# A change to a kernel

A Trainium2 kernel in Tile. Each change is traced through the code before it is run; then its result is given, and at the end why.

## The inputs

From the reference program:

~~~python
kernel_name = 'mk_adj_preln_d2_adj_256_8f8e17'
def setup_inputs(seed: int = 0):
    np.random.seed(seed)
    _w = jnp.asarray
    def _rec_inputs():
        import jax
        import jax.numpy as jnp
        _gk = jax.random.key(seed)
        x = -0.0005207 + 1.001 * jax.random.normal(jax.random.fold_in(_gk, 1), (8, 2048, 256), jnp.float32)
        _w = (1.0 + jnp.arange(2048, dtype=jnp.float32)) ** -0.5
        _w = _w / _w.mean()
        _pij = jnp.clip(0.0078125 * _w[:, None] * _w[None, :], 0.0, 1.0)
        _a = jax.random.uniform(jax.random.fold_in(_gk, 2), (2048, 2048)) < _pij
        adj = _a.astype(jnp.int32)
        return x, adj
    x, adj = _rec_inputs()
    def _L0_gnn_setup():
        import jax, jax.numpy as jnp
        import numpy as np
        import math
        CHUNK = 256
        NUM_HEADS = 4
        EPS = 1e-05
        key = jax.random.key(seed)
        ks = jax.random.split(key, 12)
        B, N, F = (4, 2048, 256)
        x = jax.random.normal(ks[0], (B, N, F), dtype=jnp.float32)
        adj_matrix = jax.random.randint(ks[1], (N, N), 0, 2, dtype=jnp.int32)
        s = 1.0 / math.sqrt(F)
        Wq = jax.random.normal(ks[2], (F, F), dtype=jnp.float32) * s
        bq = jnp.zeros((F,), dtype=jnp.float32)
        Wk = jax.random.normal(ks[3], (F, F), dtype=jnp.float32) * s
        bk = jnp.zeros((F,), dtype=jnp.float32)
        Wv = jax.random.normal(ks[4], (F, F), dtype=jnp.float32) * s
        bv = jnp.zeros((F,), dtype=jnp.float32)
        Wo = jax.random.normal(ks[5], (F, F), dtype=jnp.float32) * s
        bo = jnp.zeros((F,), dtype=jnp.float32)
        gamma = jnp.ones((F,), dtype=jnp.float32)
        beta = jnp.zeros((F,), dtype=jnp.float32)
        return {'x': x, 'adj_matrix': adj_matrix, 'Wq': Wq, 'bq': bq, 'Wk': Wk, 'bk': bk, 'Wv': Wv, 'bv': bv, 'Wo': Wo, 'bo': bo, 'gamma': gamma, 'beta': beta}
    _L0_gnn_all = _L0_gnn_setup()
    _L0_gnn_in = {k: v for k, v in _L0_gnn_all.items() if k in ('Wq', 'bq', 'Wk', 'bk', 'Wv', 'bv', 'Wo', 'bo', 'gamma', 'beta', )}
    del _L0_gnn_all
    def _L1_gnn_setup():
        import jax, jax.numpy as jnp
        import numpy as np
        IN_F = 256
        OUT_F = 256
        ALPHA = 0.01
        NEG_INF = -1000000000.0
        key = jax.random.key(seed)
        k_inp, k_adj, k_W, k_a = jax.random.split(key, 4)
        inp = jax.random.normal(k_inp, (8, 2048, IN_F), dtype=jnp.float32)
        adj = jax.random.randint(k_adj, (2048, 2048), 0, 2, dtype=jnp.int32)
        gain = 1.414
        lim_W = gain * np.sqrt(6.0 / (IN_F + OUT_F))
        W = jax.random.uniform(k_W, (IN_F, OUT_F), minval=-lim_W, maxval=lim_W, dtype=jnp.float32)
        lim_a = gain * np.sqrt(6.0 / (2 * OUT_F + 1))
        a = jax.random.uniform(k_a, (2 * OUT_F, 1), minval=-lim_a, maxval=lim_a, dtype=jnp.float32)
        return {'inp': inp, 'adj': adj, 'W': W, 'a': a}
    _L1_gnn_all = _L1_gnn_setup()
    _L1_gnn_in = {k: v for k, v in _L1_gnn_all.items() if k in ('W', 'a', )}
    del _L1_gnn_all
    return {
        "x": x,
        "adj": adj,
        "L0_gnn_Wq": _L0_gnn_in["Wq"],
        "L0_gnn_bq": _L0_gnn_in["bq"],
        "L0_gnn_Wk": _L0_gnn_in["Wk"],
        "L0_gnn_bk": _L0_gnn_in["bk"],
        "L0_gnn_Wv": _L0_gnn_in["Wv"],
        "L0_gnn_bv": _L0_gnn_in["bv"],
        "L0_gnn_Wo": _L0_gnn_in["Wo"],
        "L0_gnn_bo": _L0_gnn_in["bo"],
        "L0_gnn_gamma": _L0_gnn_in["gamma"],
        "L0_gnn_beta": _L0_gnn_in["beta"],
        "L1_gnn_W": _L1_gnn_in["W"],
        "L1_gnn_a": _L1_gnn_in["a"],
    }
~~~

## The kernel

This version passes the check below. Parts that the changes do not touch are left out, as marked.

~~~python
from contextlib import ExitStack
import concourse.bass as bass
import concourse.tile as tile
from concourse import mybir
from concourse.masks import make_identity
from concourse._compat import with_exitstack
F32 = mybir.dt.float32
BF16 = mybir.dt.bfloat16
I32 = mybir.dt.int32
I8 = mybir.dt.int8
AF = mybir.ActivationFunctionType
ALU = mybir.AluOpType
AX = mybir.AxisListType
PSUM = bass.MemoryType.PSUM
P = 128
EPS = 1e-5
HEADS = 4
CHUNK = 256
CLIP = 10.0
SLOPE = 0.01
SHIFT = 30.0
@with_exitstack
# ... lines 23 to 40 left out
):
    nc = tc.nc
    B, N, F = x.shape
    FC = F // P
    DH = F // HEADS
    Q = P // 4
    NP = HEADS // 2
    NT = N // P
    NB = 512
    TB = NB // P
    NNB = N // NB
    NCH = N // CHUNK
    KT = CHUNK // P
    SC = float(DH) ** 0.5
    assert F == 256 and DH == 64 and N % NB == 0 and KT == 2
    const = ctx.enter_context(tc.tile_pool(name="const", bufs=1))
    xpool = ctx.enter_context(tc.tile_pool(name="xpool", bufs=2))
    small = ctx.enter_context(tc.tile_pool(name="small", bufs=4))
    ps = ctx.enter_context(tc.tile_pool(name="ps", bufs=2, space=PSUM))
    def ps_s():
        return ps.tile([P, 2, 512], F32, tag="s", name="ps_s")
    def ps_n():
        return ps.tile([P, 512], F32, tag="n", name="ps_n")
    def ps_t():
        return ps.tile([P, 512], F32, tag="t", name="ps_t")
    turn_about = [False, 0]
    def ps_m():
        if turn_about[0]:
            turn_about[1] += 1
            if turn_about[1] % 2:
                return ps_n()
        return ps_t()
    def ps_h():
        return ps_s()[:, 0, :]
    nc.scalar.preload_act_table_set("natural_log_exp_and_others")
    work = ctx.enter_context(tc.tile_pool(name="work", bufs=2, reuse_waits="tile"))
    ident = const.tile([P, P], F32, name="ident")
    make_identity(nc, ident)
    ident_b = const.tile([P, P], BF16, name="ident_b")
    nc.vector.tensor_copy(ident_b, ident)
    eps = const.tile([P, 1], F32, name="eps")
    nc.gpsimd.memset(eps, EPS)
    negshift = const.tile([P, 1], F32, name="negshift")
    nc.gpsimd.memset(negshift, -SHIFT)
    ones = const.tile([P, Q], F32, name="ones")
    nc.gpsimd.memset(ones, 1.0)
    wqT = const.tile([P, FC, F], F32, name="wqT")
    wkT = const.tile([P, FC, F], F32, name="wkT")
    wvT = const.tile([P, FC, F], F32, name="wvT")
    woT = const.tile([P, FC, F], F32, name="woT")
    w1s = const.tile([P, FC, F + 2], F32, name="w1s")
    kept = ctx.enter_context(tc.tile_pool(name="kept", bufs=1, space=bass.MemoryType.DRAM))
    bound_d = [kept.tile([P, NT, NB], I8, name=f"bound_d{nb}") for nb in range(NNB)]
    bounds, bounds1 = {}, {}
    def bound_tile():
        return xpool.tile([P, NT, NB], I8, tag="bound", name="bound", bufs=2)
    def fetch_bounds(nb):
        t = bound_tile()
        nc.sync.dma_start(t, bound_d[nb])
        return t
    def store_bounds(nb):
        nc.sync.dma_start(bound_d[nb], bounds[nb])
    lone = const.tile([P, NT], F32, name="lone")
    missing = const.tile([P, NT, 2], F32, name="missing")
    g = const.tile([P, NT, F + 1], F32, name="g")
    nc.gpsimd.memset(g[:, :, F:F + 1], 1.0)
    def row(src):
        return bass.AP(tensor=src.tensor, offset=src.offset, ap=[[0, P], [1, F]])
    def row_bcast(src, name):
        t = const.tile([P, F], F32, name=name)
        nc.sync.dma_start(t, row(src))
        return t
    def column(src, name):
        t = const.tile([P, FC], F32, name=name)
        nc.sync.dma_start(t, src.rearrange("(c p) -> p c", p=P))
        return t
    def load_x(b, nb, tag, bufs):
        t = xpool.tile([P, TB, F], F32, tag=tag, name=tag, bufs=bufs)
        nc.sync.dma_start(t, x[b, nb * NB:(nb + 1) * NB, :].rearrange("(t p) f -> p t f", p=P))
        return t
    def hn_tile(name="hn"):
        return work.tile([P, 2, F], F32, tag="hn", name=name, bufs=5)
    def first(piece):
        piece.kind = "first"
        return piece
    def pe(piece):
        piece.kind = "pe"
        return piece
    def load_weight(w):
        raw = hn_tile("raw")
        nc.sync.dma_start(raw, w.rearrange("(c p) f -> p c f", p=P))
        return raw
# ... lines 133 to 141 left out
    def turn_weight(raw, wT):
        pt = ps_m()
        for di in range(FC):
            for do in range(FC):
                k = di * FC + do
                nc.tensor.transpose(pt[:, k * P:(k + 1) * P], raw[:, do, di * P:(di + 1) * P], ident)
        nc.vector.tensor_copy(wT.rearrange("p c f -> p (c f)"), pt)
    HALF = N // 2
    def load_rows(t, half):
        rows = xpool.tile([P, HALF], I32, tag="x", name="rows", bufs=NNB)
        nc.sync.dma_start(rows, adj[t * P:(t + 1) * P, half * HALF:(half + 1) * HALF])
        return rows
    def missing_of(rows, t, half):
        z = work.tile([P, HALF], BF16, tag="hn", name="z", bufs=5)
        nc.vector.tensor_scalar(
            z, rows, 0.0, 0.0, op0=ALU.is_equal, op1=ALU.add, accum_out=missing[:, t, half:half + 1]
        )
        return z
    def turn_missing(z):
        pt = ps.tile([P, 8, P], BF16, tag="t", name="ps_z")
        for k in range(8):
            nc.tensor.transpose(pt[:, k, :], z[:, k * P:(k + 1) * P], ident_b)
        return pt
    def keep_bounds(pt, t, half):
        nc.scalar.activation(
            bounds[t // TB][:, half * 8:(half + 1) * 8, (t % TB) * P:(t % TB + 1) * P], pt, AF.Copy,
            scale=-2.0 * CLIP * SC, bias=CLIP * SC,
        )
    def find_lone():
        nc.vector.tensor_reduce(lone, missing, AX.X, ALU.add)
        nc.vector.tensor_scalar(lone, lone, float(N), None, op0=ALU.is_equal)
    def adjacency(nb):
        got = {}
        parts = [(nb * TB + i, half) for i in range(TB) for half in range(2)]
        def load(i):
            got[i] = load_rows(*parts[i])
        def find(i):
            got[i] = missing_of(got[i], *parts[i])
        def turn(i):
            got[i] = turn_missing(got[i])
        def keep(i):
            if i == 0:
                bounds[nb] = bound_tile()
            keep_bounds(got.pop(i), *parts[i])
        loads = [-3, -2, 1, 2, 5, 6, 9, 10]
        finds = [0, 1, 2, 3, 8, 9, 10, 11]
        turns = [2, 2, 4, 4, 10, 10, 12, 12]
        todo = {}
        for i, (l, f, t) in enumerate(zip(loads, finds, turns)):
            todo.setdefault(l, []).append(lambda i=i: load(i))
            todo.setdefault(f, []).append(lambda i=i: find(i))
            todo.setdefault(t, []).append(pe(lambda i=i: turn(i)))
            todo.setdefault(t + 1, []).append(first(lambda i=i: keep(i)))
        todo.setdefault(17, []).append(lambda: store_bounds(nb))
        return todo
    def norm_stats(t4, mv, tiles):
        for t in tiles:
            stats = small.tile([P, 6], F32, tag="stats", name="stats")
            nc.vector.bn_stats(stats, t4[:, t, :])
            nc.vector.bn_aggr(mv[:, t, :], stats)
    def norm_power(mv, rn):
        nc.scalar.activation(rn[:, 0, :], mv[:, :, 1], AF.Ln, bias=eps)
        nc.scalar.activation(rn[:, 0, :], rn[:, 0, :], AF.Exp, scale=-0.5)
        nc.scalar.activation(rn[:, 1, :], rn[:, 0, :], AF.Copy, scale=-1.0)
    def norm_shift(engine, mv, rn):
        engine.tensor_tensor(rn[:, 1, :], rn[:, 1, :], mv[:, :, 0], op=ALU.mult)
    def norm_tiles(tag, bufs):
        mv = small.tile([P, TB, 2], F32, tag="mv", name="mv")
        rn = small.tile([P, 2, TB], F32, tag=tag, name=tag, bufs=bufs)
        return mv, rn
    def normed(t4, rn, t2):
        hn = hn_tile()
# ... lines 214 to 220 left out
        pt = ps_m()
# ... lines 222 to 224 left out
    class Projection:
        def __init__(self, b):
            self.b = b
            self.q = self.k = self.v = None
            self.adder = nc.vector
            self.x, self.mv, self.rn, self.hns, self.hT, self.pt = ({} for _ in range(6))
        def load(self, nb):
            self.x[nb] = load_x(self.b, nb, "xp", 2)
        def stats(self, nb, tiles):
            if tiles[0] == 0:
                self.mv[nb], self.rn[nb] = norm_tiles("krn", 2 * NNB)
            norm_stats(self.x[nb], self.mv[nb], tiles)
        def power(self, nb):
            norm_power(self.mv[nb], self.rn[nb])
        def shift(self, nb):
            norm_shift(self.adder, self.mv[nb], self.rn[nb])
        def norm(self, nb, t2):
            self.hns.setdefault(nb, []).append(normed(self.x[nb], self.rn[nb], t2))
        def turn(self, nb, c):
            self.put(nb, c)
            self.take(nb, c)
        def put(self, nb, c):
            if c == 0:
                self.hT[nb] = work.tile([P, FC, NB], F32, tag="hT", name="hT")
            self.pt[c] = transposed(self.hns[nb], c)
        def take(self, nb, c):
            if c == 0:
                nc.vector.tensor_copy(self.hT[nb][:, 0, :], self.pt.pop(c))
            else:
                nc.scalar.activation(self.hT[nb][:, 1, :], self.pt.pop(c), AF.Copy)
        def tiles(self):
            self.q = [work.tile([P, N], F32, tag=f"q{i}", name=f"q{i}", bufs=1) for i in range(NP)]
            self.k = [work.tile([P, N], F32, tag=f"k{i}", name=f"k{i}", bufs=1) for i in range(NP)]
        def qk(self, nb, part=None, bank=ps_m):
            cols = slice(nb * NB, (nb + 1) * NB)
            for i, (w, b_c, dst) in enumerate(((wqT, bq_c, self.q), (wkT, bk_c, self.k))):
                for do in range(FC) if part in (None, i) else ():
                    pp = bank()
                    for di in range(FC):
                        nc.tensor.matmul(
                            pp, w[:, di, do * P:(do + 1) * P], self.hT[nb][:, di, :],
                            start=di == 0, stop=di == FC - 1,
                        )
                    nc.scalar.activation(dst[do][:, cols], pp, AF.Identity, bias=b_c[:, do:do + 1])
        def values(self, nb):
            if self.v is None:
                self.v = work.tile([P, NT, F], F32, tag="v", name="v", bufs=1)
            for t2 in range(TB // 2):
                pp = ps_m()
                for i in range(2):
                    t = 2 * t2 + i
                    for di in range(FC):
                        nc.tensor.matmul(
                            pp[:, i * F:(i + 1) * F], self.hT[nb][:, di, t * P:(t + 1) * P], wvT[:, di, :],
                            start=di == 0, stop=di == FC - 1,
                        )
                t0 = nb * TB + 2 * t2
                nc.vector.tensor_tensor(
                    self.v[:, t0:t0 + 2, :], pp.rearrange("p (i f) -> p i f", i=2),
                    bv_r[:, None, :].to_broadcast([P, 2, F]), op=ALU.add,
                )
    SYNC = mybir.DependencyInfo(mybir.DependencyClass.Sync, mybir.DependencyReason.DATA)
    def fence(before, after):
        nop = nc.sync.nop()
        for x in before:
            tc.add_manual_dep(nop.ins, x.ins.name, SYNC, reason="both write one bank of PSUM")
        for x in after:
            tc.add_manual_dep(x.ins, nop.ins.name, SYNC, reason="both write one bank of PSUM")
    class Attention:
        STEPS = [(nb, j) for nb in range(NNB) for j in range(NCH)]
        ORDER = [(0, 1), (0, 0), (1, 1), (1, 0)]
        def __init__(self, proj):
            self.q, self.k, self.v = proj.q, proj.k, proj.v
            self.before, self.rest = {}, ()
            self.s, self.e, self.both, self.num, self.total, self.rz, self.prod, self.ctxT = ({} for _ in range(8))
        def logits(self, n, o, kt):
            nb, j = self.STEPS[n]
            p, i = self.ORDER[o]
            rows = slice(i * DH, (i + 1) * DH)
            if kt == 0:
                self.s[n, o] = ps_s()
            for c in range(4):
                at = (j * KT + kt) * P + c * Q
                nc.tensor.matmul(
                    self.s[n, o][c * Q:(c + 1) * Q, kt, :], self.k[p][rows, at:at + Q],
                    self.q[p][rows, nb * NB:(nb + 1) * NB], start=True, stop=True,
                )
        def values(self, n, half, c, kt):
            nb, j = self.STEPS[n]
            rows = slice(half * DH, (half + 1) * DH)
            started = (n, c) in self.num
            if not started:
                self.num[n, c] = ps_n()
            made = []
            for h in range(HEADS):
                p, i = divmod(h, 2)
                at = h * DH + c * Q
                made.append(nc.tensor.matmul(
                    self.num[n, c][h * Q:(h + 1) * Q, :], self.v[rows, j * KT + kt, at:at + Q],
                    self.e[n, p][rows, i * KT + kt, :],
                    start=not started, stop=half == (1 if c else 0) and kt == KT - 1,
                ))
            return made
        def sums(self, n, half):
            rows = slice(half * DH, (half + 1) * DH)
            if half:
# ... lines 331 to 338 left out
        def clip(self, n, o):
            nb, j = self.STEPS[n]
            p, i = self.ORDER[o]
            if (n, p) not in self.e:
                self.e[n, p] = work.tile([P, 2 * KT, NB], F32, tag="e", name="e", bufs=5)
            nc.vector.scalar_tensor_tensor(
                self.e[n, p][:, i * KT:(i + 1) * KT, :], self.s.pop((n, o)), -CLIP * SC,
                bounds[nb][:, j * KT:(j + 1) * KT, :], op0=ALU.max, op1=ALU.min,
            )
        def exponentials(self, n, o):
            p, i = self.ORDER[o]
            e = self.e[n, p][:, i * KT:(i + 1) * KT, :]
            nc.scalar.activation(e, e, AF.Exp, scale=1.0 / SC)
        def add(self, n, p):
            self.both[n, p] = work.tile([P, 2, NB], F32, tag="both", name="both")
            e = self.e[n, p].rearrange("p (i k) q -> p k i q", k=KT)
            nc.gpsimd.tensor_tensor(self.both[n, p], e[:, 0], e[:, 1], op=ALU.add)
        def invert(self, n):
            rz = self.rz[n] = work.tile([P, NB], F32, tag="rz", name="rz", bufs=1)
            nc.scalar.activation(rz, self.total.pop(n), AF.Ln)
            nc.scalar.activation(rz, rz, AF.Exp, scale=-1.0)
        def scale(self, n, c):
            nb, j = self.STEPS[n]
            if j == 0 and c == 0:
                self.ctxT[nb] = work.tile([P, 2, NB], F32, tag="ctx", name="ctxT")
            if j > 0 and c == 0:
                self.prod[n] = work.tile([P, 2, NB], F32, tag="prod", name="prod", bufs=1)
            dst = self.ctxT[nb] if j == 0 else self.prod[n]
            nc.vector.tensor_tensor(dst[:, c, :], self.num.pop((n, c)), self.rz[n], op=ALU.mult)
        def gather(self, n):
            nb, j = self.STEPS[n]
            if j > 0:
                nc.gpsimd.dma_start(self.ctxT[nb], self.prod.pop(n), accum_op=ALU.add)
        def has(self, n):
            return 0 <= n < len(self.STEPS)
        def early(self, part):
            if part == 0:
                for kt in range(KT):
                    self.logits(0, 0, kt)
                    self.logits(0, 1, kt)
            elif part == 1:
                for o in range(2):
                    self.clip(0, o)
                    self.exponentials(0, o)
                for kt in range(KT):
                    self.logits(0, 2, kt)
                    self.logits(0, 3, kt)
            else:
                self.clip(0, 2)
                self.exponentials(0, 2)
                self.clip(0, 3)
                for kt in range(KT):
                    self.logits(1, 0, kt)
                self.add(0, 0)
        def begin(self, f, pieces=()):
            self.run(pieces, "first")
            if self.has(f - 3):
                made = {}
                for kt in range(KT):
                    for half, c in ((0, 0), (1, 1)):
                        made.setdefault(c, []).extend(self.values(f - 3, half, c, kt))
                for c in range(2):
                    fence(self.before.pop((f - 3, c)), made[c])
            if self.has(f - 1):
                self.clip(f - 1, 0)
            if self.has(f - 3):
                self.invert(f - 3)
            if self.has(f - 2):
                self.exponentials(f - 2, 3)
            if self.has(f - 1):
                self.exponentials(f - 1, 0)
            self.run(pieces, "pe")
            if self.has(f - 1):
                for kt in range(KT):
                    self.logits(f - 1, 1, kt)
                    self.logits(f - 1, 2, kt)
            if self.has(f - 3):
                self.scale(f - 3, 0)
                self.scale(f - 3, 1)
            if self.has(f - 2):
                self.add(f - 2, 1)
            if self.has(f - 3):
                self.gather(f - 3)
            self.rest = pieces
        def end(self, f, pieces=()):
            self.run(pieces, "first")
            if self.has(f - 1):
# ... lines 426 to 455 left out
        @staticmethod
        def run(pieces, kind):
            for piece in pieces:
                if getattr(piece, "kind", None) == kind:
                    piece()
    class Between:
        def __init__(self, nb, proj, attention, sd, sums):
            self.nb, self.proj, self.attention, self.sd, self.sums = nb, proj, attention, sd, sums
            self.hn0, self.pp, self.hns = {}, {}, []
            self.adder = nc.gpsimd
        def load(self):
            self.x4 = load_x(self.proj.b, self.nb, "x", NNB)
        def residual(self, t2):
            self.hn0[t2] = normed(self.x4, self.proj.rn[self.nb], t2)
        def output(self, t2):
            ctxT = self.attention.ctxT[self.nb]
            pp = self.pp[t2] = ps_m()
            for i in range(2):
                t = 2 * t2 + i
                for c in range(FC):
                    nc.tensor.matmul(
                        pp[:, i * F:(i + 1) * F], ctxT[:, c, t * P:(t + 1) * P], woT[:, c, :],
                        start=c == 0, stop=c == FC - 1,
                    )
        def take(self, t2):
            if t2 == 0:
                self.o4 = work.tile([P, TB, F], F32, tag="o4", name="o4", bufs=1)
                self.mv, self.rn = norm_tiles("rn", 2 * NNB)
            nc.vector.tensor_tensor(
                self.o4[:, 2 * t2:2 * t2 + 2, :], self.pp[t2].rearrange("p (i f) -> p i f", i=2),
                self.hn0[t2], op=ALU.add,
            )
        def bias(self, t2):
            hn = self.hn0[t2]
            self.adder.tensor_tensor(hn, hn, bo_r[:, None, :].to_broadcast([P, 2, F]), op=ALU.add)
        def stats(self, tiles):
            norm_stats(self.o4, self.mv, tiles)
        def power(self):
            norm_power(self.mv, self.rn)
        def shift(self):
            norm_shift(self.adder, self.mv, self.rn)
        def scaled(self, tiles):
            for t in tiles:
                o = self.o4[:, t, :]
                nc.scalar.activation(
                    o, o, AF.Identity, bias=self.rn[:, 1, t:t + 1], scale=self.rn[:, 0, t:t + 1]
                )
        def gamma(self, t2):
            o = self.o4[:, 2 * t2:2 * t2 + 2, :]
            self.adder.tensor_tensor(o, o, gamma_r[:, None, :].to_broadcast([P, 2, F]), op=ALU.mult)
        def beta(self, t2):
            x2 = self.x4[:, 2 * t2:2 * t2 + 2, :]
            self.adder.tensor_tensor(x2, x2, beta_r[:, None, :].to_broadcast([P, 2, F]), op=ALU.add)
        def add(self, t2):
            two = slice(2 * t2, 2 * t2 + 2)
            self.adder.tensor_tensor(self.x4[:, two, :], self.x4[:, two, :], self.o4[:, two, :], op=ALU.add)
        def stats1(self, tiles):
            if tiles[0] == 0:
                self.mv1, self.rn1 = norm_tiles("rn", 2 * NNB)
            norm_stats(self.x4, self.mv1, tiles)
        def power1(self):
            norm_power(self.mv1, self.rn1)
        def shift1(self):
            norm_shift(self.adder, self.mv1, self.rn1)
        def norm1(self, t2):
            self.hns.append(normed(self.x4, self.rn1, t2))
        def turn1(self, c):
            self.pt = getattr(self, "pt", {})
            self.pt[c] = transposed(self.hns, c)
        def keep1(self, c):
            if c == 0:
                self.hT = work.tile([P, FC, NB], F32, tag="hT", name="hT")
            nc.scalar.activation(
                self.hT[:, c, :], self.pt.pop(c), AF.Copy, accum_out=self.sums[:, self.nb, c:c + 1]
            )
        def values(self, t):
            pp = self.pp[t] = ps_m()
            for di in range(FC):
                nc.tensor.matmul(
                    pp[:, 0:F + 2], self.hT[:, di, t * P:(t + 1) * P], w1s[:, di, :],
                    start=di == 0, stop=di == FC - 1,
                )
        def keep(self, t):
            pp = self.pp[t]
            at = self.nb * TB + t
            nc.scalar.activation(g[:, at, 0:F], pp[:, 0:F], AF.Copy)
            nc.vector.tensor_copy(self.sd[:, :, at], pp[:, F:F + 2])
        def ends(self, part):
            if part == 0:
                self.turn1(0)
                self.keep1(0)
                self.turn1(1)
                self.keep1(1)
            else:
                for t in range(TB):
                    self.values(t)
                    self.keep(t)
        def beside(self, values):
            todo = {
                -3: [self.load],
                3: [lambda: self.residual(0)],
                4: [lambda: self.residual(1)],
                5: [lambda: self.bias(0)],
                6: [lambda: self.bias(1)],
                8: [pe(lambda: self.output(0)), pe(lambda: self.output(1)), lambda: self.beta(0)],
                9: [
                    first(lambda: self.take(0)), first(lambda: self.stats([0])),
                    first(lambda: self.take(1)), first(lambda: self.stats([1])), lambda: self.stats([2]),
                ],
                10: [lambda: self.stats([3]), lambda: self.beta(1)],
                12: [self.power],
                13: [self.shift],
                14: [lambda: self.scaled(range(TB))],
                15: [lambda: self.gamma(0)],
                16: [lambda: self.gamma(1)],
                18: [lambda: self.add(0)],
                20: [lambda: self.add(1)],
            }
            def at(n, *pieces):
                todo.setdefault(n, []).extend(pieces)
            if self.nb == NNB - 2:
                return todo
            for t, n in enumerate((20, 22, 26, 28)):
                at(n, lambda t=t: self.stats1([t]))
            at(29, self.power1)
            at(30, self.shift1)
            if self.nb == 1 or values:
                at(31, lambda: self.norm1(0))
                at(32, lambda: self.norm1(1))
            if values:
                for c in range(FC):
                    at(34, pe(lambda c=c: self.turn1(c)))
                    at(35, first(lambda c=c: self.keep1(c)))
                for t in range(TB):
                    at(36 + t // 2 * 2, pe(lambda t=t: self.values(t)))
                    at(37 + t // 2 * 2, first(lambda t=t: self.keep(t)))
            return todo
    class Layer1:
        def __init__(self, b, blocks, sd, sums):
            self.b, self.blocks, self.sd, self.sums = b, blocks, sd, sums
            self.src = {}
            self.cd = small.tile([P, 2, NT], F32, tag="cd", name="cd", bufs=2)
        def mean(self):
            hsum = self.hsum
            pm = ps_m()[:, 0:F]
            for c in range(FC):
                nc.tensor.matmul(
                    pm, hsum[:, c:c + 1].to_broadcast([P, P]), w1s[:, c, 0:F], start=c == 0, stop=c == FC - 1
                )
            self.average = work.tile([P, F], F32, tag="mean", name="mean", bufs=1)
            nc.scalar.activation(self.average, pm, AF.Relu, scale=1.0 / N)
        def total(self):
            hsum = self.hsum = small.tile([P, FC], F32, tag="hsum", name="hsum", bufs=1)
            nc.vector.tensor_reduce(hsum, self.sums.rearrange("p n c -> p c n"), AX.X, ALU.add)
        def targets(self, t0=0, t1=NT):
            d = self.sd[:, 1, t0:t1]
            nc.scalar.activation(self.cd[:, 0, t0:t1], d, AF.Exp)
            nc.scalar.activation(self.cd[:, 1, t0:t1], d, AF.Exp, scale=SLOPE, bias=negshift)
        def sources(self, nb):
            pt = ps_m() if nb < 2 or nb % 2 else ps_s()[:, 0, :]
            for i in range(TB):
                t = TB * nb + i
                nc.tensor.transpose(
                    pt[:, i * P:(i + 1) * P], self.sd[:, 0, t:t + 1].to_broadcast([P, P]), ident
                )
            self.src[nb] = work.tile([P, NB], F32, tag="hn", name="src", bufs=5)
            nc.scalar.activation(self.src[nb], pt, AF.Exp, scale=1.0 - SLOPE, bias=negshift)
        def weights(self, nb, j4):
            w = work.tile([P, 4, NB], F32, tag="e", name="w", bufs=5)
            for i in range(4):
                j = 4 * j4 + i
                nc.vector.tensor_scalar(
                    w[:, i, :], self.src[nb], self.cd[:, 0, j:j + 1], self.cd[:, 1, j:j + 1],
                    op0=ALU.mult, op1=ALU.max,
                )
                if i % 2:
                    two = w[:, i - 1:i + 1, :]
                    nc.vector.scalar_tensor_tensor(
                        two, bounds1[nb][:, j - 1:j + 1, :], 0.0, two, op0=ALU.is_gt, op1=ALU.mult
                    )
            return w
        def accumulators(self, nb):
            if nb % 2 == 0:
                return [a[:, i, :] for a in (ps_s(), ps_s()) for i in range(2)]
            return [ps_n(), ps_t(), ps_n(), ps_t()]
# ... lines 641 to 650 left out
        def finish(self, nb, accs, store=False):
            x4 = self.blocks[nb].x4
            for t in range(TB):
                acc = accs[t]
                rz = small.tile([P, 1], F32, tag="rz1", name="rz1")
                nc.vector.tensor_scalar(rz, acc[:, F:F + 1], 1e-37, None, op0=ALU.max)
                nc.vector.reciprocal(rz, rz)
                r = work.tile([P, F], F32, tag="r", name="r")
                nc.scalar.activation(r, acc[:, 0:F], AF.Relu, scale=rz)
                nc.vector.scalar_tensor_tensor(
                    r, self.average, lone[:, nb * TB + t:nb * TB + t + 1], r, op0=ALU.mult, op1=ALU.add
                )
                nc.gpsimd.tensor_tensor(x4[:, t, :], x4[:, t, :], r, op=ALU.add)
                if store:
                    at = (nb * TB + t) * P
                    nc.sync.dma_start(out[self.b, at:at + P, :], x4[:, t, :])
        def store(self, nb):
            nc.sync.dma_start(
                out[self.b, nb * NB:(nb + 1) * NB, :].rearrange("(t p) f -> p t f", p=P), self.blocks[nb].x4
            )
    E = mybir.EngineType
    ctx.enter_context(tc.manual_schedule(engines={E.PE, E.DVE, E.Activation, E.Pool, E.SP}))
    STEPS = len(Attention.STEPS)
    STEPS2 = 2 * STEPS
    HALVES = STEPS2 + 6
    PER = STEPS2 // NNB
    proj = Projection(0)
    turn_about[0] = True
    raws = {}
    proj.load(0)
    for name, w in (("q", wq), ("k", wk), ("v", wv)):
        raws[name] = load_weight(w)
    bq_c = column(bq, "bq_c")
    bk_c = column(bk, "bk_c")
    bv_r = row_bcast(bv, "bv_r")
    proj.load(1)
    nearest = [(t, half) for t in range(2 * TB) for half in range(2)]
    rows = {i: load_rows(*nearest[i]) for i in range(4)}
    proj.stats(0, range(TB))
    proj.power(0)
    for name, wT in (("q", wqT), ("k", wkT), ("v", wvT)):
        turn_weight(raws[name], wT)
    proj.shift(0)
    proj.norm(0, 0)
    proj.norm(0, 1)
    proj.turn(0, 0)
    proj.turn(0, 1)
    proj.tiles()
    bo_r = row_bcast(bo, "bo_r")
    gamma_r = row_bcast(gamma, "gamma_r")
    beta_r = row_bcast(beta, "beta_r")
    found = {}
    def find(*parts):
        for i in parts:
            found[i] = missing_of(rows.pop(i), *nearest[i])
            if i + 4 < len(nearest):
                rows[i + 4] = load_rows(*nearest[i + 4])
    def bound(*parts):
        for i in parts:
            keep_bounds(turn_missing(found.pop(i)), *nearest[i])
    find(0, 1)
    for nb in range(2):
        bounds[nb] = bound_tile()
    proj.stats(1, range(TB))
    proj.power(1)
    proj.shift(1)
    for nb in range(NNB - 1):
        bound(4 * nb, 4 * nb + 1)
        proj.norm(nb + 1, 0)
        proj.qk(nb, 0, ps_h)
        find(4 * nb + 2, 4 * nb + 3)
        proj.norm(nb + 1, 1)
        bound(4 * nb + 2, 4 * nb + 3)
        proj.qk(nb, 1, ps_h)
        find(4 * nb + 4, 4 * nb + 5)
        if nb + 2 < NNB:
            proj.load(nb + 2)
        proj.turn(nb + 1, 0)
        proj.turn(nb + 1, 1)
        if nb + 2 < NNB:
            proj.stats(nb + 2, range(TB))
            proj.power(nb + 2)
            proj.shift(nb + 2)
        proj.values(nb)
    bound(12, 13)
    proj.qk(NNB - 1, 0, ps_h)
    att = Attention(proj)
    att.early(0)
    find(14, 15)
    proj.qk(NNB - 1, 1)
    att.early(1)
    bound(14, 15)
    proj.values(NNB - 1)
    att.early(2)
    def layer1_weight():
        nc.sync.dma_start(w1s[:, :, 0:F], w1.rearrange("(c p) f -> p c f", p=P))
    def layer1_vector(i):
        a_r = work.tile([P, F], F32, tag="r", name="a_r")
        nc.sync.dma_start(a_r, row(a1[i * F:(i + 1) * F, 0]))
        prod = hn_tile("prod")
        for c in range(FC):
            nc.vector.scalar_tensor_tensor(
                prod[:, c, :], w1s[:, c, 0:F], 1.0, a_r, op0=ALU.mult, op1=ALU.mult,
                accum_out=w1s[:, c, F + i:F + i + 1],
            )
    once = {
        1: [lambda: raws.update(o=load_output_weight(wo)), layer1_weight],
        2: [lambda: store_bounds(0), lambda: store_bounds(1)],
        5: [pe(lambda: turn_weight(raws["o"], woT))],
        6: [lambda: layer1_vector(0)],
        7: [lambda: layer1_vector(1)],
        HALVES - PER: [find_lone],
    }
    for nb in range(2, NNB):
        for n, pieces in sorted(adjacency(nb).items()):
            once.setdefault(max((nb - 1) * PER + n, 0), []).extend(pieces)
    projs = {0: proj, 1: Projection(1)}
    projs[1].adder = nc.gpsimd
    unfinished = None
    for b in range(B):
        sd = small.tile([P, 2, NT], F32, tag="sd", name="sd", bufs=2)
        sums = small.tile([P, NNB, FC], F32, tag="sums", name="sums", bufs=2)
        blocks = [Between(nb, projs[b], att, sd, sums) for nb in range(NNB)]
        zero, low, mid, last = blocks
        ahead = projs.get(b + 1)
        one = Layer1(b, blocks, sd, sums)
        pieces1 = [(nb, j4) for nb in range(NNB) for j4 in range(NT // 4)]
        ws, accs = {}, {}
        todo = {}
        def at(n, *pieces):
            todo.setdefault(n, []).extend(pieces)
        def weights(i):
            ws[i] = one.weights(*pieces1[i])
        def early(i):
            one.products(accs[0], ws.pop(i), i)
        def fetch(of, nb):
            of[nb] = fetch_bounds(nb)
        for nb in range(NNB - 1):
            for n, pieces in blocks[nb].beside(nb == 0 and not ahead).items():
                at((nb + 1) * PER + n, *pieces)
        if b == 0:
            for n, pieces in once.items():
                at(n, *pieces)
            for nb in range(NNB):
                n = 4 * nb + 4
                at(n - 3, lambda nb=nb: ahead.load(nb))
                for t in range(TB):
                    at(n + t, lambda nb=nb, t=t: ahead.stats(nb, [t]))
                at(n + 4, lambda nb=nb: ahead.power(nb))
                at(n + 5, lambda nb=nb: ahead.shift(nb))
        else:
            at(6, lambda: fetch(bounds, 1))
            at(PER + 4, lambda: fetch(bounds, 2))
            at(2 * PER + 4, lambda: fetch(bounds, 3))
        at(3 * PER + 4, lambda: fetch(bounds1, 0))
        at(STEPS2 + 2, lambda: fetch(bounds1, 1))
        at(STEPS2 - 6, last.load)
        at(STEPS2 - 1, lambda: last.residual(0))
        at(STEPS2, lambda: last.residual(1))
        at(STEPS2 + 1, lambda: last.bias(0))
        at(STEPS2 + 2, lambda: last.bias(1))
        at(STEPS2 + 3, lambda: last.beta(0))
        at(STEPS2 + 4, lambda: last.beta(1))
        at(STEPS2 + 2, pe(lambda: low.turn1(0)), pe(lambda: low.turn1(1)))
        at(STEPS2 + 3, first(lambda: low.keep1(0)), first(lambda: low.keep1(1)))
        if ahead:
            at(STEPS2 - 14, lambda: ahead.load(0))
            at(STEPS2 - 13, lambda: ahead.load(1))
            at(STEPS2 - 11, lambda: ahead.norm(0, 0))
            at(STEPS2 - 10, lambda: ahead.norm(0, 1))
            for c in range(FC):
                at(STEPS2 - 2, pe(lambda c=c: ahead.put(0, c)))
                at(STEPS2 - 1, first(lambda c=c: ahead.take(0, c)))
            at(STEPS2 + 2, pe(lambda: ahead.tiles()), pe(lambda: ahead.qk(0, 0, ps_h)), lambda: ahead.norm(1, 0))
            at(STEPS2 + 3, pe(lambda: ahead.qk(0, 1, ps_h)), lambda: ahead.norm(1, 1))
        else:
            at(STEPS2 - 1, lambda: one.targets(0, TB))
            at(STEPS2, pe(lambda: one.sources(0)))
        turn_about[0] = False
        for n in sorted(todo):
            if n < 4:
                for piece in todo.pop(n):
                    piece()
        for f in range(2, STEPS + 3):
            if f == STEPS + 2:
                turn_about[0] = True
            att.begin(f, todo.pop(2 * f, []))
            if unfinished:
                unfinished()
                unfinished = None
            att.end(f, todo.pop(2 * f + 1, []))
        assert not todo
        for block in blocks:
            block.adder = nc.vector
        if ahead:
# ... lines 846 to 891 left out
            ahead.qk(2, 1)
            zero.ends(1)
            ahead.turn(3, 0)
            ahead.turn(3, 1)
            ahead.values(2)
            last.ends(0)
            ahead.qk(3, 0)
            last.ends(1)
            one.total()
            one.targets()
            one.sources(0)
            one.sources(1)
            ahead.qk(3, 1)
            weights(0)
            one.mean()
            weights(1)
            ahead.values(3)
        else:
            mid.stats1(range(TB))
            low.ends(1)
            mid.power1()
            mid.shift1()
            mid.norm1(0)
            mid.norm1(1)
            one.targets(TB, 2 * TB)
            weights(0)
            last.output(0)
            last.output(1)
            last.take(0)
            last.take(1)
            mid.ends(0)
            mid.ends(1)
            last.stats(range(TB))
            last.power()
            last.shift()
            weights(1)
            last.scaled(range(TB))
            one.targets(2 * TB, 3 * TB)
            accs[0] = one.accumulators(0)
            early(0)
            for t2 in range(2):
                last.gamma(t2)
                last.add(t2)
            last.stats1(range(TB))
            last.power1()
            last.shift1()
            weights(2)
            last.norm1(0)
            last.norm1(1)
            early(1)
            last.ends(0)
            last.ends(1)
            early(2)
            one.total()
            one.targets(3 * TB, NT)
            one.sources(1)
            weights(3)
            one.mean()
            weights(4)
        far = projs[b + 2] = Projection(b + 2) if b + 2 < B else None
        for i, (nb, j4) in enumerate(pieces1):
            if not ahead and i < 3:
                continue
            if i + 2 < len(pieces1):
                weights(i + 2)
            if nb not in accs:
                accs[nb] = one.accumulators(nb)
            if j4 == 1 and nb + 1 < NNB and nb + 1 not in one.src:
                one.sources(nb + 1)
            one.products(accs[nb], ws.pop(i), j4)
            if j4 == 0 and nb > 0:
                one.finish(nb - 1, accs[nb - 1])
            if j4 == 0 and nb > 0 and nb + 1 < NNB:
                fetch(bounds1, nb + 1)
            if ahead and (nb, j4) == (NNB - 1, 0):
                fetch(bounds, 0)
            if j4 == 1 and nb > 0:
                one.store(nb - 1)
            if far and i in (0, 2, 5, 8):
                far.load((0, 2, 5, 8).index(i))
            if far and i in (1, 3, 6, 9):
                n = (1, 3, 6, 9).index(i)
                far.stats(n, range(TB))
                far.power(n)
                far.shift(n)
            if ahead and i == len(pieces1) - 4:
                att = Attention(ahead)
            if ahead and i >= len(pieces1) - 4 and i < len(pieces1) - 1:
                att.early(i - (len(pieces1) - 4))
        if ahead:
            def unfinished(one=one, acc=accs[NNB - 1]):
                one.finish(NNB - 1, acc)
                one.store(NNB - 1)
        else:
            one.finish(NNB - 1, accs[NNB - 1], store=True)
_INS = [
    "x", "adj", "L0_gnn_Wq", "L0_gnn_bq", "L0_gnn_Wk", "L0_gnn_bk", "L0_gnn_Wv", "L0_gnn_bv",
    "L0_gnn_Wo", "L0_gnn_bo", "L0_gnn_gamma", "L0_gnn_beta", "L1_gnn_W", "L1_gnn_a",
]
def kernel(**inputs):
# ... lines 992 to 998 left out
    for name in _INS:
        a = _np.ascontiguousarray(inputs[name])
        arrays[f"in_{name}_dram"] = a
        args.append(nc.dram_tensor(f"in_{name}_dram", a.shape, _mybir.dt.from_np(a.dtype), kind="ExternalInput").ap())
    shape = tuple(arrays["in_x_dram"].shape)
    args.append(nc.dram_tensor("out_0_dram", shape, F32, kind="ExternalOutput").ap())
# ... lines 1005 to 1009 left out
~~~

## The check

Each version is built for the chip and then run in the instruction-level simulator with its race detector on. The run must end, and the outputs must be finite and agree with the reference within bounds. A version can fail by a data race, a semaphore race, a deadlock, NaN or inf, wrong values, a read of memory that it has not written, or a refusal by the build. The simulator fills memory that was never written with NaN and refuses most reads of bytes that still belong to an earlier tile. Tile gives a tile its slot at its first write; tiles of one tag take their slots in the order in which the code first writes them, while other ready work may be reordered; a deadlock over slots is found when the kernel is built. The race detector takes semaphore waits and drains, with what follows from them, as order. Queue order serves between TensorE's matmuls and transposes, except in the row-tile case below; on another engine it does not order a compute instruction's write after an earlier compute instruction's read, whatever the distance. It also counts as data races, when nothing orders them, two engines on one PSUM bank and 32-partition quadrant, reads included; two matmuls from different row tiles of one tiling mode into one bank and quadrant; and two Pool instructions in which different Q7 cores both read or both write the same 16 partitions, the cores being counted from each operand's start partition. A wait on an engine's compute instruction covers its earlier compute instructions. Most reads of SBUF or PSUM bytes last written under another tensor's name are refused, padding included.

## Change 1, to the kernel above

~~~diff
--- before.py
+++ after.py
@@ -163,36 +163,35 @@
             nc.tensor.transpose(pt[:, k, :], z[:, k * P:(k + 1) * P], ident_b)
         return pt
     def keep_bounds(pt, t, half):
-        nc.scalar.activation(
-            bounds[t // TB][:, half * 8:(half + 1) * 8, (t % TB) * P:(t % TB + 1) * P], pt, AF.Copy,
-            scale=-2.0 * CLIP * SC, bias=CLIP * SC,
-        )
+        nb, rows, cols = t // TB, slice(half * 8, (half + 1) * 8), slice((t % TB) * P, (t % TB + 1) * P)
+        if nb in bounds:
+            dst = bounds[nb][:, rows, cols]
+        else:
+            dst = work.tile([P, 8, P], I8, tag="r", name="bound_part")
+        nc.scalar.activation(dst, pt, AF.Copy, scale=-2.0 * CLIP * SC, bias=CLIP * SC)
+        if nb not in bounds:
+            nc.scalar.dma_start(bound_d[nb][:, rows, cols], dst)
     def find_lone():
         nc.vector.tensor_reduce(lone, missing, AX.X, ALU.add)
         nc.vector.tensor_scalar(lone, lone, float(N), None, op0=ALU.is_equal)
-    def adjacency(nb):
-        got = {}
-        parts = [(nb * TB + i, half) for i in range(TB) for half in range(2)]
+    found = {}
+    def adjacency(parts):
         def load(i):
-            got[i] = load_rows(*parts[i])
+            rows[i] = load_rows(*parts[i])
         def find(i):
-            got[i] = missing_of(got[i], *parts[i])
+            found[i] = missing_of(rows.pop(i), *parts[i])
         def turn(i):
-            got[i] = turn_missing(got[i])
+            found[i] = turn_missing(found[i])
         def keep(i):
-            if i == 0:
-                bounds[nb] = bound_tile()
-            keep_bounds(got.pop(i), *parts[i])
-        loads = [-3, -2, 1, 2, 5, 6, 9, 10]
-        finds = [0, 1, 2, 3, 8, 9, 10, 11]
-        turns = [2, 2, 4, 4, 10, 10, 12, 12]
+            keep_bounds(found.pop(i), *parts[i])
+        finds = [9, 11, 15, 17, 21, 23, 29, 31]
+        turns = [12, 12, 18, 18, 26, 26, 32, 32]
         todo = {}
-        for i, (l, f, t) in enumerate(zip(loads, finds, turns)):
-            todo.setdefault(l, []).append(lambda i=i: load(i))
+        for i, (f, t) in enumerate(zip(finds, turns)):
+            todo.setdefault(f - 6, []).append(lambda i=i: load(i))
             todo.setdefault(f, []).append(lambda i=i: find(i))
             todo.setdefault(t, []).append(pe(lambda i=i: turn(i)))
             todo.setdefault(t + 1, []).append(first(lambda i=i: keep(i)))
-        todo.setdefault(17, []).append(lambda: store_bounds(nb))
         return todo
     def norm_stats(t4, mv, tiles):
         for t in tiles:
@@ -383,13 +382,14 @@
                 for kt in range(KT):
                     self.logits(0, 2, kt)
                     self.logits(0, 3, kt)
-            else:
+            elif part == 2:
                 self.clip(0, 2)
                 self.exponentials(0, 2)
                 self.clip(0, 3)
+                self.add(0, 0)
+            if part == 3:
                 for kt in range(KT):
                     self.logits(1, 0, kt)
-                self.add(0, 0)
         def begin(self, f, pieces=()):
             self.run(pieces, "first")
             if self.has(f - 3):
@@ -550,7 +550,7 @@
                 for t in range(TB):
                     self.values(t)
                     self.keep(t)
-        def beside(self, values):
+        def beside(self):
             todo = {
                 -3: [self.load],
                 3: [lambda: self.residual(0)],
@@ -579,16 +579,9 @@
                 at(n, lambda t=t: self.stats1([t]))
             at(29, self.power1)
             at(30, self.shift1)
-            if self.nb == 1 or values:
+            if self.nb == 1:
                 at(31, lambda: self.norm1(0))
                 at(32, lambda: self.norm1(1))
-            if values:
-                for c in range(FC):
-                    at(34, pe(lambda c=c: self.turn1(c)))
-                    at(35, first(lambda c=c: self.keep1(c)))
-                for t in range(TB):
-                    at(36 + t // 2 * 2, pe(lambda t=t: self.values(t)))
-                    at(37 + t // 2 * 2, first(lambda t=t: self.keep(t)))
             return todo
     class Layer1:
         def __init__(self, b, blocks, sd, sums):
@@ -684,7 +677,8 @@
     bk_c = column(bk, "bk_c")
     bv_r = row_bcast(bv, "bv_r")
     proj.load(1)
-    nearest = [(t, half) for t in range(2 * TB) for half in range(2)]
+    all_parts = [(t, half) for t in range(NT) for half in range(2)]
+    nearest = all_parts[:-8]
     rows = {i: load_rows(*nearest[i]) for i in range(4)}
     proj.stats(0, range(TB))
     proj.power(0)
@@ -693,13 +687,10 @@
     proj.shift(0)
     proj.norm(0, 0)
     proj.norm(0, 1)
+    proj.load(2)
     proj.turn(0, 0)
     proj.turn(0, 1)
     proj.tiles()
-    bo_r = row_bcast(bo, "bo_r")
-    gamma_r = row_bcast(gamma, "gamma_r")
-    beta_r = row_bcast(beta, "beta_r")
-    found = {}
     def find(*parts):
         for i in parts:
             found[i] = missing_of(rows.pop(i), *nearest[i])
@@ -715,33 +706,42 @@
     proj.power(1)
     proj.shift(1)
     for nb in range(NNB - 1):
-        bound(4 * nb, 4 * nb + 1)
         proj.norm(nb + 1, 0)
         proj.qk(nb, 0, ps_h)
-        find(4 * nb + 2, 4 * nb + 3)
+        bound(6 * nb, 6 * nb + 1)
         proj.norm(nb + 1, 1)
-        bound(4 * nb + 2, 4 * nb + 3)
+        if nb + 3 < NNB:
+            proj.load(nb + 3)
+        find(6 * nb + 2, 6 * nb + 3)
         proj.qk(nb, 1, ps_h)
-        find(4 * nb + 4, 4 * nb + 5)
-        if nb + 2 < NNB:
-            proj.load(nb + 2)
+        bound(6 * nb + 2, 6 * nb + 3)
         proj.turn(nb + 1, 0)
         proj.turn(nb + 1, 1)
+        find(6 * nb + 4, 6 * nb + 5)
         if nb + 2 < NNB:
             proj.stats(nb + 2, range(TB))
             proj.power(nb + 2)
             proj.shift(nb + 2)
         proj.values(nb)
-    bound(12, 13)
+        bound(6 * nb + 4, 6 * nb + 5)
+        if nb == 0:
+            bo_r = row_bcast(bo, "bo_r")
+            gamma_r = row_bcast(gamma, "gamma_r")
+            beta_r = row_bcast(beta, "beta_r")
+        find(6 * nb + 6, 6 * nb + 7)
     proj.qk(NNB - 1, 0, ps_h)
     att = Attention(proj)
     att.early(0)
-    find(14, 15)
+    bound(18, 19)
     proj.qk(NNB - 1, 1)
+    find(20, 21)
     att.early(1)
-    bound(14, 15)
+    bound(20, 21)
+    find(22, 23)
     proj.values(NNB - 1)
     att.early(2)
+    bound(22, 23)
+    att.early(3)
     def layer1_weight():
         nc.sync.dma_start(w1s[:, :, 0:F], w1.rearrange("(c p) f -> p c f", p=P))
     def layer1_vector(i):
@@ -761,9 +761,8 @@
         7: [lambda: layer1_vector(1)],
         HALVES - PER: [find_lone],
     }
-    for nb in range(2, NNB):
-        for n, pieces in sorted(adjacency(nb).items()):
-            once.setdefault(max((nb - 1) * PER + n, 0), []).extend(pieces)
+    for n, pieces in adjacency(all_parts[-8:]).items():
+        once.setdefault(n, []).extend(pieces)
     projs = {0: proj, 1: Projection(1)}
     projs[1].adder = nc.gpsimd
     unfinished = None
@@ -786,22 +785,22 @@
         def fetch(of, nb):
             of[nb] = fetch_bounds(nb)
         for nb in range(NNB - 1):
-            for n, pieces in blocks[nb].beside(nb == 0 and not ahead).items():
+            for n, pieces in blocks[nb].beside().items():
                 at((nb + 1) * PER + n, *pieces)
         if b == 0:
             for n, pieces in once.items():
                 at(n, *pieces)
-            for nb in range(NNB):
-                n = 4 * nb + 4
-                at(n - 3, lambda nb=nb: ahead.load(nb))
-                for t in range(TB):
-                    at(n + t, lambda nb=nb, t=t: ahead.stats(nb, [t]))
-                at(n + 4, lambda nb=nb: ahead.power(nb))
-                at(n + 5, lambda nb=nb: ahead.shift(nb))
+            beats = [(12, 13, 18, 19), (32, 33, 34, 35), (37, 39, 45, 46), (47, 49, 50, 51)]
+            for nb, ns in enumerate(beats):
+                at(ns[0] - 6, lambda nb=nb: ahead.load(nb))
+                for t, n in enumerate(ns):
+                    at(n, lambda nb=nb, t=t: ahead.stats(nb, [t]))
+                at(ns[-1] + 1, lambda nb=nb: ahead.power(nb))
+                at(ns[-1] + 2, lambda nb=nb: ahead.shift(nb))
         else:
             at(6, lambda: fetch(bounds, 1))
-            at(PER + 4, lambda: fetch(bounds, 2))
-            at(2 * PER + 4, lambda: fetch(bounds, 3))
+        at(PER + 4, lambda: fetch(bounds, 2))
+        at(2 * PER + 4, lambda: fetch(bounds, 3))
         at(3 * PER + 4, lambda: fetch(bounds1, 0))
         at(STEPS2 + 2, lambda: fetch(bounds1, 1))
         at(STEPS2 - 6, last.load)
@@ -824,8 +823,10 @@
             at(STEPS2 + 2, pe(lambda: ahead.tiles()), pe(lambda: ahead.qk(0, 0, ps_h)), lambda: ahead.norm(1, 0))
             at(STEPS2 + 3, pe(lambda: ahead.qk(0, 1, ps_h)), lambda: ahead.norm(1, 1))
         else:
-            at(STEPS2 - 1, lambda: one.targets(0, TB))
-            at(STEPS2, pe(lambda: one.sources(0)))
+            at(STEPS2 - 6, lambda: zero.norm1(0))
+            at(STEPS2 - 5, lambda: zero.norm1(1))
+            at(STEPS2 + 4, pe(lambda: zero.turn1(0)), pe(lambda: zero.turn1(1)))
+            at(STEPS2 + 5, first(lambda: zero.keep1(0)), first(lambda: zero.keep1(1)))
         turn_about[0] = False
         for n in sorted(todo):
             if n < 4:
@@ -907,16 +908,22 @@
             weights(1)
             ahead.values(3)
         else:
-            mid.stats1(range(TB))
-            low.ends(1)
+            for t in range(TB):
+                zero.values(t)
+                zero.keep(t)
+                mid.stats1([t])
+            one.targets(0, TB)
+            one.sources(0)
             mid.power1()
             mid.shift1()
+            low.ends(1)
+            weights(0)
             mid.norm1(0)
             mid.norm1(1)
             one.targets(TB, 2 * TB)
-            weights(0)
             last.output(0)
             last.output(1)
+            weights(1)
             last.take(0)
             last.take(1)
             mid.ends(0)
@@ -924,9 +931,9 @@
             last.stats(range(TB))
             last.power()
             last.shift()
-            weights(1)
             last.scaled(range(TB))
             one.targets(2 * TB, 3 * TB)
+            one.sources(1)
             accs[0] = one.accumulators(0)
             early(0)
             for t2 in range(2):
@@ -944,7 +951,6 @@
             early(2)
             one.total()
             one.targets(3 * TB, NT)
-            one.sources(1)
             weights(3)
             one.mean()
             weights(4)
@@ -978,6 +984,8 @@
                 att = Attention(ahead)
             if ahead and i >= len(pieces1) - 4 and i < len(pieces1) - 1:
                 att.early(i - (len(pieces1) - 4))
+                if i == len(pieces1) - 2:
+                    att.early(3)
         if ahead:
             def unfinished(one=one, acc=accs[NNB - 1]):
                 one.finish(NNB - 1, acc)
~~~

### Trace

1. Hunks in order.
 - `keep_bounds`: writes either a resident `bounds[nb]` or a `[P,8,P]` I8 tile of tag "r", then an ACT-queue DMA into `bound_d[nb]`.
 - `adjacency(parts)`: only the last 8 parts, using the kernel's `rows` and `found`; tags "x", "hn", "t".
 - `early`: `logits(1,0)` becomes part 3.
 - `beside`: the `values` pieces (batch 7, block 0) are gone.
 - Prologue: 24 parts; `proj.load` and row broadcasts moved.
 - Batch 0: new beats for `ahead.load/stats`; `fetch(bounds,2/3)` in every batch.
 - Last batch: `zero.norm1` at `STEPS2-6` and `-5`, `zero.turn1` at `+4`, `keep1` at `+5`; targets and sources move to the tail.
 - Tail: `zero.values`, `low.ends(1)`, weights reordered; `early(3)` added.

2. Constants: NNB=4, NCH=8, so STEPS=32, STEPS2=64, PER=16, HALVES=70. Half-step 2f goes to `begin(f)`, 2f+1 to `end(f)`.

3. Names. In `keep_bounds`, `rows` is a local slice. In `adjacency`, `rows` and `found` are free names of the kernel, bound before the pieces run. `find(22,23)` pops the last prologue rows, so keys 0..7 can be reused. `bo_r`, `gamma_r` and `beta_r` are assigned at nb=0, before Between uses them. Nothing here.

4. Are `bound_d[2]` and `bound_d[3]` complete before their fetch? Parts 16..23 (t=8..11, nb=2) are kept by `bound(16,17)` to `bound(22,23)`, all before the loop; the fetch is at 20. Parts 24..31 (nb=3) are kept at 13,13,19,19,27,27,33,33; the fetch is at 36. Until 36, 3 is not in `bounds`, so every one goes out by DMA. The eight pieces cover 16 rows by 512 columns. Tile tracks the write-read dependency, with the semaphores on DMA completion.

5. Is the "r" tile legal? It holds 8*128 = 1024 bytes, as `[P,F]` F32 does. ACT writes I8 to SBUF and reads PSUM; the DMA reads SBUF only. The next writer of the slot waits for the DMA. Size and operands are fine.

6. Slots of "bound" (2): bounds0, bounds1, then the fetch of 2 at 20. Clips of n=7 are issued by about half-step 17. The fetch of 3 at 36 follows n=15 (f=16/17). `bounds1[0]` at 52 follows n=23 (f=24/25). No cycle.

7. Slots of "x" (4). Row loads at 3,5,9,11,15,17,23,25; finds at 9,11,15,17,21,23,29,31; `zero.load` at 13, `low.load` at 29. At 29 the live tiles are zero, row 6, row 7 and low: exactly 4. Mid at 45 and last at 58 make 4 again. Strict rotation would trouble even the passing code (zero then many rows), so slots come from a free pool. This fits.

8. "xp" (2), batch 0: loads at 6,26,31,41, stats ending at 19,35,46,51. At 31 blocks 1 and 2 are live. `ahead.load(0)` at 50 sits beside block 3; `load(1)` at 51 is appended after `stats(3,[3])`. It fits. `power(0)` at 20 precedes `norm(0,0)` at 53.

9. "hn" (5), batch 0: z at 9,11 turned at 12; 15,17 at 18; residuals 19,20 held to `take` at 25; z 21,23 turned at 26, making 4. z at 29,31 turned at 32. In the prologue at most 2 norms and 2 z are live. Fine.

10. "hn" in the last batch (`not ahead`). Writers and last readers:
 - `zero.norm1` at 58 and 59, read by `zero.turn1` at 68;
 - `low.norm1` at 32+31=63 and 32+32=64, read by `low.turn1` at 66;
 - `last.residual` at 63 and 64, read by `last.take` in the tail;
 - mid's residuals end at 57.
 After 59 two are live; after 63 four; `low.norm1(1)` at 64 is the fifth (the beside pieces are appended first); `last.residual(1)` at 64 is the sixth, with `bufs=5`. Before the change, zero's pair was released at 50 and `sources(0)` took one: exactly 5.

11. Can the sixth tile wait harmlessly? The first release comes from TensorE at 66: `pe(low.turn1(0)), pe(low.turn1(1))`. Each transposes one chunk of both of low's tiles, so both calls must be issued. The inputs, `low.norm1(0)` and `(1)`, are ahead of the stalled write, so they do not block. The rest depends on whether TensorE needs the stalled engine before it gets there.

12. Which engine stalls? `normed` is partly left out. `rn` holds a scale and a negated mean product, the form `scaled` feeds to ACT as `bias` and `scale`; ACT is likely. Manual scheduling keeps ACT in code order, so everything of ACT after half-step 64 waits, among it `invert(30)` in `begin(33)`.

13. What does TensorE need in `begin(33)`? `values(30)` needs exponentials up to `(30,3)`, issued in `begin(32)` before rest pieces, and num slots released by `scale(29)`; both are served. `low.turn1(0)` and `(1)` each take a PSUM tile. `turn_about[0]` is False until f=34, so both come from tag "t", with 2 slots.

14. Is a "t" slot held then? `self.total` is read by `invert(f - 3)`, so `total[30]` is written in `end(32)` or earlier. The allocation in `sums` is left out. PSUM has 8 banks: s takes 4, n takes 2, t takes 2. The two num tiles fill n, and the logits rotate through s, which leaves t as the natural home. The printed order agrees: `self.run(pieces, "pe")` comes after `self.invert(f - 3)`, so two "t" tiles can be had there. Then `turn1(1)` waits for `invert(30)`, `invert(30)` sits behind `last.residual(1)` on ACT, and that waits for `turn1(1)`. A closed cycle.

15. If `total` lay elsewhere, the stall would resolve: `logits(31,3)` needs only DVE clips, and the e slots are released by TensorE and Pool. If `normed` ran on DVE instead, the work behind it on DVE would wait.

16. Remaining tail: hT has zero's and low's tiles in 2 slots, both read before `mid.ends(0)`. hn there: last 2, src 1, mid 2, making 5; `last.take` and `mid.ends` free them before `sources(1)`. `early(3)` runs after part 2, and `logits(1,0)` precedes `clip(1,0)`. These hold.

17. Weighing: data paths, DRAM order and spaces close. The one overrun is six "hn" tiles over five slots at half-step 64 of the last batch. Through the "t" slot and `invert(30)` it most plausibly closes into a cycle, found at the build. The doubt rests on the unseen lines of `sums` and `normed`. Forecast: deadlock.

Verdict before the run: it deadlocks (chance of passing: 24 in 100).

### Result

The version deadlocked.

~~~text
DeadlockException: Deadlock detected!
Tile hn_36199 (needed by I-36200, InstActivation from kernel.py::215) is waiting for a slot of tag 'hn' (without tag= or offset=, a tile's tag is its name) of pool 'work' (bufs=5); all of that tag's slots are held by hn_35858, hn_35900, hn_36124, hn_36128, hn_36195.
Tile ps_t_36272 (needed by I-36273, InstMatmult from kernel.py::222) is waiting for a slot of tag 't' of pool 'ps' (bufs=2); all of that tag's slots are held by ps_t_36227, ps_t_36267.
If the tiles on a line above must be live at the same time, raise bufs= for their tag or give some of them another tag.
  line 1013, in kernel: with _tile.TileContext(nc) as tc:
~~~

## Trying a fix

Steps 10 to 14 found this: hn_36199 fits `last.residual(1)` at half-step 64, with five tiles held, and ps_t_36272 likely `low.turn1(1)`, blocked behind `invert(30)`. With `bufs=5` and the six writes kept where they are, a repair must release zero's pair before 63, when `low.norm1` begins; 62 and 63 are where `ahead.put` and `ahead.take` stood.

~~~diff
--- before.py
+++ after.py
@@ -826,6 +826,6 @@
             at(STEPS2 - 6, lambda: zero.norm1(0))
             at(STEPS2 - 5, lambda: zero.norm1(1))
-            at(STEPS2 + 4, pe(lambda: zero.turn1(0)), pe(lambda: zero.turn1(1)))
-            at(STEPS2 + 5, first(lambda: zero.keep1(0)), first(lambda: zero.keep1(1)))
+            at(STEPS2 - 2, pe(lambda: zero.turn1(0)), pe(lambda: zero.turn1(1)))
+            at(STEPS2 - 1, first(lambda: zero.keep1(0)), first(lambda: zero.keep1(1)))
         turn_about[0] = False
         for n in sorted(todo):
~~~

TensorE now releases zero's two tiles at 62, so low's and last's four fit in five slots. The two "t" tiles at 62 and 63 repeat the use by `ahead.put` and `ahead.take` in earlier batches. "hT" still holds zero and low, both read before `mid.ends(0)`; the tail peaks at five "hn" tiles. What remains is a race or wrong value that the deadlock hid, for instance in the new DMAs into `bound_d`. Chance of passing: 84 in 100.

The patched version passed the check.

The pass confirms that no deadlock remains in the patched version, which was not run on a chip; it does not show where the softmax total lay. The patch cures the fault and gives up only the late place of zero's turn and keep. "A repair must release zero's pair before 63" is too strong: the fifth slot is filled at 64, where "pe" pieces run before the rest, so turning there also suffices by the count.

## Why change 1 failed

A slot of a tag passes on only after its tile's last reader, and an engine under `manual_schedule` keeps code order. A write that waits for a slot must therefore not precede, on its engine, work that the releasing reader needs. `bufs=`, the code's order and the message give the rule. Before the change, zero's pair was turned at half-step 50, which left room for `sources(0)` and the four later tiles.

On a chip. The build stops while the instructions are being ordered, so no program exists and nothing reaches a chip.

The trace in hindsight. Steps 10 to 14 decided it. The recount agrees: six writes at 58, 59, 63, 63, 64 and 64, with the first releases at 66. Steps 12 and 14 rested on left-out lines of `normed` and `sums`. The message settles step 12, since the waiting write is an InstActivation, and confirms that both "t" slots were held; that one of them is the total stays likely. Of step 15's alternatives, the stall did not resolve and the blocked instruction is not a VectorE one. The pass of the patched version, in which only zero's turn and keep moved, bears out the count.

To carry over. When pieces are moved on a hand-ordered schedule, list each tile of the shared tag with its first write and last read, and count those live at every new write. Where the count exceeds `bufs`, check whether the engine that stalls must first serve the engine that releases.
